# A change to a kernel

A Trainium2 kernel in raw Bass. Each change is traced through the code before it is run; then its result is given, and at the end why.

## The inputs

From the reference program:

~~~python
kernel_name = 'mk_flamingo_gated_d1_seqx_r4_ee61b5'
~~~

The reference program's inputs, by name, type and shape:

~~~text
x: float32 [4, 512, 256]
ctx_1024: float32 [4, 512, 256]
g_xattn: float32 [1]
g_ffn: float32 [1]
L0_xattn_W_proj: float32 [256, 256]
L0_xattn_b_proj: float32 [256]
L0_ffn_Wg: float32 [8, 256]
L0_ffn_W1: float32 [8, 512, 256]
L0_ffn_W2: float32 [8, 512, 256]
L0_ffn_W3: float32 [8, 256, 512]
~~~

## The kernel

This version passes the check below. Parts that the changes do not touch are left out, as marked.

~~~python
from contextlib import ExitStack
import numpy as np
import concourse.bass as bass
from concourse import mybir
F32 = mybir.dt.float32
BF16 = mybir.dt.bfloat16
F16 = mybir.dt.float16
U32 = mybir.dt.uint32
I32 = mybir.dt.int32
ALU = mybir.AluOpType
ACT = mybir.ActivationFunctionType
AX = mybir.AxisListType
P = 128
B, T, D = 4, 512, 256
H, HD, WINDOW = 16, 16, 64
E, FI, TOPK = 8, 512, 2
NTOK = B * T
TPB = T // P
NT = NTOK // P
DB, FB = D // P, FI // P
# ... lines 21 to 24 left out
PARTS = 6 * HD
ROWS = PARTS + 3
GROUP = 4
NG = H // GROUP
SLOTS_OF = (((0, 1, 2), (3, 5), (4,)), ((2, 3, 4), (1, 5), (0,)))
NEG = -1e30
REGION = NTOK + P
NTILES = NTOK * TOPK // P + E - 1
# ... lines 33 to 37 left out
STAGES = (0, 1, 2, 0, 1, 2, 0, 1, 3, 4, 5, 6, 2, 0, 1, 3)
def stage_of(i):
    n = i - E
    before = [m for m in range(n) if STAGES[m] == STAGES[n]]
# ... lines 42 to 56 left out
SHEADS = [(0, 3), (3, 3), (6, 2)]
NS = DB * len(SHEADS)
def max_unit(i):
    half, i = divmod(i, NS * TPB // 2)
# ... lines 61 to 63 left out
def constants():
# ... lines 65 to 67 left out
    for kind in range(3):
# ... lines 69 to 92 left out
    c[:, C_P] = p
    pad = np.zeros((E + SPARE, P, ROW), np.float32)
# ... lines 95 to 116 stand in the diff
            if b + 1 < B and first <= v:
                due = min(NS * TPB, -(-NS * TPB * (v + 1 - first) // (last - first)))
            banks = [("smax", b + 1, u) for u in range(taken, due)]
            taken = due
# ... lines 121 to 133 left out
            elif b > 0:
                steps.append(("pv", b - 1, 4 * NG - 1))
                steps.append(("yout", b - 1, NG - 1))
            steps += banks[2:]
# ... lines 138 to 147 stand in the diff
                    if SCANS[i] == (b, v):
                        steps.append(("wscan", i))
# ... lines 150 to 153 left out
            else:
                steps += {0: [("wturn",)], 1: [("wcast",)]}.get(v, [])
                if 2 <= v < 4 * NG - 1:
# ... lines 157 to 163 stand in the diff
    steps.append(("yout", B - 1, NG - 1))
    b = B - 1
    highs, lows = iter(range(splits, NCHUNKS)), iter(range(splits, NCHUNKS))
    last = ["high", ("yturn", b, NG - 1), "high", ("ynorm", b, NG - 1), ("pturn", b, 0), ("pturn", b, 1), "high", "low", "low",
            ("proj", b, 0), "high", "low", ("proj", b, 1), ("ln2", b), "high", "low", ("xn2", b), "high", "low", ("gturn", b, 0),
            ("gturn", b, 1), "high", ("gate", b, 0), ("gate", b, 1), ("top2", b, 0), ("gates", b, 0), ("rank", b, 0),
            "high", "low", ("scores2", b), ("top2", b, 1), ("gates", b, 1), ("rank", b, 1), ("send", b, 0),
            ("send", b, 1), ("table",)]
    for step in last:
# ... lines 173 to 175 left out
def routed(b, part):
    if b == B - 1:
# ... lines 178 to 193 stand in the diff
        def bank(name, n=1):
            return stack.enter_context(nc.psum_tensor(name, [P, 512 * n], F32))
        def sem(name):
            return stack.enter_context(nc.semaphore(name))
        CF, CB = sb("CF", [P, NCF]), sb("CB", [P, NCB], BF16)
        X = sb("X", [P, NT, D])
        C = sb("C", [P, 2, TPB, D])
        VA = sb("VA", [P, 2, TPB, H, 2 * HD])
        XN = sb("XN", [P, TPB, DB, HD, H // DB])
        PART = sb("PART", [P, 2, 3, DB, T], BF16)
        RES = sb("RES", [P, DB, T])
        QS = sb("QS", [P, 2, H, T], BF16)
        KS = sb("KS", [P, 2, H, T], BF16)
# ... lines 207 to 209 left out
        WRAW = W1S[:, 1:1 + E, :]
        WP, WG, BT = sb("WP", [P, DB, D]), sb("WG", [P, DB, E]), sb("BT", [P, D])
        YS = sb("YS", [P, T])
        YN = sb("YN", [P, TPB, D])
        YR = sb("YR", [P, TPB, GROUP])
# ... lines 215 to 221 stand in the diff
        VE2, RS2 = sb("VE2", [P, TPB]), sb("RS2", [P, TPB])
        GT = sb("GT", [P, 2])
# ... lines 224 to 242 left out
        UP = sb("UP", [P, 3], I32)
        DOWN = sb("DOWN", [P, 3])
# ... lines 245 to 251 stand in the diff
        WF = [W1S[:, :, :].rearrange("p e i -> p (e i)").bitcast(F16),
              KS[:, :, :, :].rearrange("p a h t -> p (a h t)").bitcast(F16),
# ... lines 254 to 268 left out
        PT = [bank("PT0"), bank("PT1")]
        PS = [bank("PS0"), bank("PS1")]
        PK = [bank("PK0"), bank("PK1")]
        PY = bank("PY")
        PM = bank("PM")
        tail = {("pturn", B - 1, 0): PT[0], ("pturn", B - 1, 1): PT[1], ("proj", B - 1, 0): PS[0],
# ... lines 275 to 277 left out
        for half in range(2):
            tail["pturn", B - 2, half] = tail["gturn", B - 2, half] = PT[half]
# ... lines 280 to 289 stand in the diff
        x_in = [sem(f"x_in{b}") for b in range(B)]
        ctx_in_ready = [sem(f"ctx_in{b}") for b in range(B)]
        small_in, pad_in, spare_out = (sem(n) for n in (
            "small_in", "pad_in", "spare_out"))
        ones_in, w_in, cb_in = sem("ones_in"), sem("w_in"), sem("cb_in")
        setup_done, tanh_done, bias_done = sem("setup_done"), sem("tanh_done"), sem("bias_done")
        pool_step, dve_step, act_step = sem("pool_step"), sem("dve_step"), sem("act_step")
        var_ready, rstd_ready, var2_ready, rstd2_ready = (sem(n) for n in (
            "var_ready", "rstd_ready", "var2_ready", "rstd2_ready"))
        ct_in = [sem(f"ct_in{b}") for b in range(B)]
# ... lines 300 to 306 stand in the diff
        k_ready, exp_ready, pv_done = sem("k_ready"), sem("exp_ready"), sem("pv_done")
        y_out = sem("y_out")
        pm_full, pm_free = sem("pm_full"), sem("pm_free")
        xn2_ready, sel_ready, pos_ready, sent = sem("xn2_ready"), sem("sel_ready"), sem("pos_ready"), sem("sent")
        rows_copied = sem("rows_copied")
        diff_ready, ediff_ready = sem("diff_ready"), sem("ediff_ready")
        ends_ready = sem("ends_ready")
        w_raw_in = [sem(f"w_raw_in{e}") for e in range(E)]
        stage_in = [sem(f"stage_in{i}") for i in range(max(STAGES) + 1)]
        w_scanned, w_power, em_ready, scales_ready, w_high, w_low = (sem(n) for n in (
            "w_scanned", "w_power", "em_ready", "scales_ready", "w_high", "w_low"))
        gates_ready = sem("gates_ready")
        xhigh_ready, xlow_ready = sem("xhigh_ready"), sem("xlow_ready")
        table_ready, tile_admitted = sem("table_ready"), sem("tile_admitted")
        xt_in = [sem(f"xt_in{i}") for i in range(4)]
        xg_in = [sem(f"xg_in{i}") for i in range(8)]
        ht_in = [sem(f"ht_in{i}") for i in range(4)]
        f_h1, f_sil, f_h2, f_hs, f_high, f_low, f_y, f_yo = (sem(n) for n in (
            "f_h1", "f_sil", "f_h2", "f_hs", "f_high", "f_low", "f_y", "f_yo"))
        f_gate, f_cross = sem("f_gate"), sem("f_cross")
        x_out, silu_loaded = sem("x_out"), sem("silu_loaded")
        f_added = [sem("f_added0"), sem("f_added1")]
# ... lines 329 to 331 left out
        def raw(i):
            w, e = SPLIT_ORDER[i]
            return WRAW[:, e, :] if w == 0 else STAGE[stage_of(i)[0]]
        def keys_of(t, j):
# ... lines 336 to 358 stand in the diff
            for e in experts:
                row = queue.value_load(PPOS[0:1, e:e + 1], min_val=e * REGION, max_val=e * REGION + NTOK)
                queue.dma_start(xs[bass.ds(row, P), :], PAD[:, e, :]).then_inc(spare_out, 16)
        @block.sync
        def _(sp):
            def load_x(b):
                sp.dma_start(X[:, b * TPB:(b + 1) * TPB, :], x[b * T:(b + 1) * T, :].rearrange(
                    "(t p) d -> p t d", p=P)).then_inc(x_in[b], 16)
            def load_ctx(b):
                sp.dma_start(C[:, b % 2, :, :], ctx_in[b * T:(b + 1) * T, :].rearrange(
                    "(t p) d -> p t d", p=P)).then_inc(ctx_in_ready[b], 16)
            def load_turned(b):
                sp.dma_start(CT[:, :, :], ctx_t[:, :, b * T:(b + 1) * T]).then_inc(ct_in[b], 16)
            load_x(0)
            sp.dma_start(CF[:, :], cst[:, :]).then_inc(const_in, 16)
            load_turned(0)
            sp.dma_start(CB[:, :].bitcast(I32), cstb[:, :]).then_inc(cb_in, 16)
            for step in steps:
                if step[0] == "wload":
                    i = step[1]
                    sp.wait_ge(w_scanned, i - E + 1)
                    sp.dma_start(WRAW[:, i % E], (w2, w3, w1)[i // E][:, i % E].rearrange(
# ... lines 381 to 387 stand in the diff
                    w, e = SPLIT_ORDER[i]
                    if w == 0:
                        continue
                    if i == E:
                        sp.wait_ge(v_ready, B)
                    stage, _, before = stage_of(i)
                    if before is not None:
                        sp.wait_ge(w_low, before + 1)
                    elif stage >= 3:
                        sp.wait_ge(pv_done, 16 * B)
                    sp.dma_start(STAGE[stage], (w1, w2, w3)[w][:, e].rearrange(
# ... lines 399 to 442 stand in the diff
            sp.wait_ge(table_ready, 1)
            sp.wait_ge(sent, 16 * NT * TOPK)
            sp.wait_ge(spare_out, 16 * (1 + E))
            def row_of(j):
                return sp.value_load(TX[0:1, 0, j:j + 1], min_val=0, max_val=(E * REGION + (SPARE - 1) * P))
            def load(j, row):
                sp.dma_start_transpose(XT[:, j % 4, :, :, :].rearrange("p s b t -> p (s b) t"),
                                       xs[bass.ds(row, P), 0:D].bitcast(F16)).then_inc(xt_in[j % 4], 16)
            def turn_h(j):
                if j >= 4:
                    sp.wait_ge(f_y, j - 3)
                sp.wait_ge(f_low, j + 1)
# ... lines 455 to 467 left out
        def _(pool):
            done = [0]
            def chain(ins):
                done[0] += 1
                ins.then_inc(pool_step, 1)
                pool.wait_ge(pool_step, done[0])
# ... lines 474 to 477 left out
            for step in steps:
                kind = step[0]
                if kind == "ln1":
                    b = step[1]
                    pool.wait_ge(var_ready, b + 1)
# ... lines 483 to 502 stand in the diff
                    pool.wait_ge(xn_ready, 4 * (b + 1))
                    pool.wait_ge(bias_done, 1)
# ... lines 505 to 513 left out
                elif kind == "gturn" and step[2] == 1:
                    b = step[1]
                    pool.wait_ge(xlow_ready, b + 1)
                    pool.tensor_copy(XRH[1][:, :, D:2 * D], XRH[0][:, :, D:2 * D]).then_inc(rows_copied, 1)
# ... lines 518 to 528 left out
            def scatter(j):
                before = pool.value_load(TX[0:1, 2, j:j + 1], min_val=16, max_val=16 * NTILES) if j else None
# ... lines 531 to 533 left out
                if j:
                    pool.wait_ge(f_added[(j + 1) % 2], before)
# ... lines 536 to 543 left out
        def _(act):
            for step in steps:
# ... lines 546 to 559 stand in the diff
                    else:
                        act.wait_ge(q_turned, 4 * (b + 1))
# ... lines 562 to 568 stand in the diff
                    act.wait_ge(small_in, 16 * 3)
# ... lines 570 to 576 stand in the diff
                elif kind == "score":
                    b, v, pair = step[1:]
                    kt, n = v % 4, 16 * b + v
# ... lines 580 to 583 left out
                    act.wait_ge(k_ready, 2 * n + pair + 1)
# ... lines 585 to 588 left out
                elif kind == "yout":
                    b, g = step[1:]
# ... lines 591 to 597 stand in the diff
                    act.wait_ge(xn2_ready, 4 * (b + 1))
                    nc.scalar.activation(XRH[k][:, :, 0:D], XN2, ACT.Copy, scale=X_SCALE).then_inc(xhigh_ready, 1)
                elif kind == "whigh":
# ... lines 601 to 604 left out
                    if i == E:
                        act.wait_ge(k_ready, 32 * (B - 1))
                    if i == 2 * E:
                        act.wait_ge(k_ready, 32 * B)
# ... lines 609 to 657 left out
        def _(dve):
            done = [0]
            use = [0]
# ... lines 661 to 690 left out
            for step in steps:
# ... lines 692 to 702 left out
                elif kind == "xn":
# ... lines 704 to 706 left out
                    if b:
                        dve.wait_ge(q_turned, 4 * b)
                    for t in range(TPB):
                        nc.vector.tensor_scalar(
                            XN[:, t, :, :, :], X[:, 4 * b + t, :].rearrange("p (h b c) -> p b c h", b=DB, h=H // DB),
                            MV[:, b, t, 0:1], RS[:, b, t:t + 1], ALU.subtract, ALU.mult).then_inc(xn_ready, 1)
# ... lines 713 to 719 stand in the diff
                        dve.wait_ge(parts_ready[1 - side], 2 * b + 2 * side)
                    one, two, three = (PART[:, side, part, :, :] for part in range(3))
# ... lines 722 to 727 left out
                    nc.vector.tensor_copy(two, RES[:, :, :]).then_inc(parts_ready[side], 1)
                    dve.wait_ge(parts_ready[side], 2 * b + 1)
                    nc.vector.tensor_tensor(three, RES[:, :, :], two, ALU.subtract).then_inc(parts_ready[side], 1)
# ... lines 731 to 749 left out
                elif kind == "mturn":
# ... lines 751 to 754 left out
                    nc.vector.tensor_copy(MT[:, b % 2, :], PM[0:3 * H, 0:T // 2].bitcast(BF16)
                                          ).then_inc(pm_free, 1)
                elif kind == "ynorm":
# ... lines 758 to 771 stand in the diff
                elif kind == "proj":
                    b, half = step[1:]
# ... lines 774 to 776 left out
                    nc.vector.scalar_tensor_tensor(
                        out=X[:, i:i + 2, :], in0=bank_of(step)[:, :].rearrange("p (t d) -> p t d", t=2), scalar=TG[:, 0:1],
                        in1=X[:, i:i + 2, :], op0=ALU.mult, op1=ALU.add).then_inc(pm_free, 1)
                    dve.wait_ge(pm_free, use[0])
# ... lines 781 to 787 left out
                    chain(last)
                    nc.vector.tensor_scalar(VE2[:, :], MV2[:, :, 1], EPS, None, ALU.add).then_inc(var2_ready, 1)
# ... lines 790 to 796 stand in the diff
                        nc.vector.tensor_scalar(XN2[:, t, :], X[:, 4 * b + t, :], MV2[:, t, 0:1],
                                                RS2[:, t:t + 1], ALU.subtract, ALU.mult).then_inc(xn2_ready, 1)
                elif kind == "wscan":
                    i = step[1]
                    dve.wait_ge(w_raw_in[i % E], 16 * (i // E + 1))
# ... lines 802 to 840 left out
                elif kind in ("gate", "scores2"):
                    if kind == "scores2":
                        step = ("gate", B - 1, 1)
                    b, half = step[1:]
# ... lines 845 to 923 left out
            def gate(j):
# ... lines 925 to 933 left out
            for j in range(NTILES + 3):
                if j < NTILES:
                    product(j)
                    gate(j)
                if j >= 3:
# ... lines 939 to 950 stand in the diff
            idle = {("pv", B - 1, 4 * NG - 1): (3, PK[0]), ("yturn", B - 1, NG - 1): (3, PK[0]),
                    ("pturn", B - 1, 1): (3, PK[0]), ("proj", B - 1, 1): (26, PK[0]), ("gturn", B - 1, 1): (3, PS[0])}
            pe.wait_ge(const_in, 16)
            for before, step in zip([None] + steps, steps + [None]):
# ... lines 955 to 958 left out
                kind = step[0]
                if kind == "qturn":
# ... lines 961 to 968 stand in the diff
                            last = nc.tensor.transpose(PT[blk][:, t * P:(t + 1) * P],
                                                       XN[:, t, blk, :, :].rearrange("p c h -> p (c h)"), ident)
                        last.then_inc(q_turned, 1)
                elif kind == "smax":
                    b, (t, heads) = step[1], max_unit(step[2])
                    if step == ("smax", 0, 0):
                        pe.wait_ge(cb_in, 16)
# ... lines 976 to 986 stand in the diff
                    i = NS * TPB * b + step[2]
                    nh = len(heads)
                    bank_, taken = max_bank(i)
                    if taken > 0:
                        pe.wait_ge(max_taken, taken)
# ... lines 992 to 1003 left out
                                                    start=False, stop=True, skip_group_check=True)
                    last.then_inc(s_ready, 1)
# ... lines 1006 to 1023 stand in the diff
                    b, v, pair = step[1:]
                    g, kt, n = v // 4, v % 4, 16 * b + v
# ... lines 1026 to 1031 left out
                    if n >= 1:
                        pe.wait_ge(exp_ready, 2 * n + pair - 1)
                    bank_ = PK[pair][:, 0:2 * w].rearrange("p (h q) -> p h q", h=2)
                    nc.tensor.matmul(bank_, ident_b,
# ... lines 1036 to 1042 stand in the diff
                    last.then_inc(k_ready, 1)
                elif kind == "pv":
                    b, v = step[1:]
                    g, kt, n = v // 4, v % 4, 16 * b + v
                    lo, hi, _ = queries_of(kt)
                    pe.wait_ge(exp_ready, 2 * n + 2)
                    if v == 0:
                        pe.wait_ge(v_ready, b + 1)
                        if b == 0:
                            pe.wait_ge(setup_done, 4)
                    if kt == 0 and n > 0:
# ... lines 1054 to 1082 stand in the diff
                            c = (t * DB + blk) * P
                            last = nc.tensor.transpose(bank_of(step)[:, c:c + P], src[:, blk * P:(blk + 1) * P], ident)
                    last.then_inc(pm_full, 1)
# ... lines 1086 to 1097 stand in the diff
                            last = nc.tensor.matmul(bank_of(step)[:, t * n:(t + 1) * n], ts_of(step)[:, t, blk, :], w[:, blk, :],
                                                    start=(blk == 0), stop=(blk == DB - 1))
                    last.then_inc(pm_full, 1)
                elif kind == "rank":
# ... lines 1102 to 1111 stand in the diff
                    nc.tensor.matmul(bank_[:, 0:n], CB[:, C_ONE:C_ONE + P],
                                     AC[:, t0:t1, :].rearrange("p t e -> p (t e)"),
# ... lines 1114 to 1118 left out
            def products(bank_, turned, blocks, w, e, n, done):
# ... lines 1120 to 1124 left out
                last.then_inc(done, 1)
# ... lines 1126 to 1134 left out
            def hidden(j, r, e):
                pe.wait_ge(xt_in[r % 4], 4 * (j - r % 4) + 16)
                products(P1[r % 2], XT[:, r % 4], DB, 0, e, FI, f_h1)
                products(P2[r % 2], XT[:, r % 4], DB, 1, e, FI, f_h2)
# ... lines 1139 to 1145 stand in the diff
            pe.wait_ge(w_low, NCHUNKS)
            first = [expert(j) for j in range(3)]
# ... lines 1148 to 1206 left out
~~~

## The check

Each version is built for the chip and then run in the instruction-level simulator with its race detector on. The run must end, and the outputs must be finite and agree with the reference within bounds. A version can fail by a data race, a semaphore race, a deadlock, NaN or inf, wrong values, a read of memory that it has not written, or a refusal by the build. The simulator fills memory that was never written with NaN and refuses most reads of bytes that still belong to an earlier tile. The race detector takes semaphore waits and drains, with what follows from them, as order. Queue order serves between TensorE's matmuls and transposes, except in the row-tile case below; on another engine it does not order a compute instruction's write after an earlier compute instruction's read, whatever the distance. It also counts as data races, when nothing orders them, two engines on one PSUM bank and 32-partition quadrant, reads included; two matmuls from different row tiles of one tiling mode into one bank and quadrant; and two Pool instructions in which different Q7 cores both read or both write the same 16 partitions, the cores being counted from each operand's start partition. A wait on an engine's compute instruction covers its earlier compute instructions. Most reads of SBUF or PSUM bytes last written under another tensor's name are refused, padding included.

## Change 1, to the kernel above

~~~diff
--- before.py
+++ after.py
@@ -95,22 +95,28 @@
     spare = np.maximum(np.arange(E + SPARE) - E + 1, 0)
     pad[:, :, D] = (NTOK + spare[:, None] * P + p[None, :]).astype(np.int32).view(np.float32)
     return c, np.ascontiguousarray(cb), pad
-SCAN_UNIT = ((10, 11, 12, 13, 14, 15), (0, 0, 1, 1, 2, 2, 3, 3, 4), (0, 0, 1, 1, 2, 2, 3, 3, 4))
+SCAN_UNIT = ((8, 9, 10, 11, 12, 13, 14, 15), (2, 6, 11, 12, 13, 14, 14, 15), (2, 4, 6, 7, 9, 10, 12, 13))
 SCANS = [(b, v) for b, units in enumerate(SCAN_UNIT) for v in units]
-PREPARE = {2: ["ln1"], 12: ["xn"], 13: ["kpart1", "qturn", "xbias"], 14: ["ksplit", "qpart1"], 15: ["qsplit"]}
+PREPARE = ({7: ["kpart1", "ln1"], 8: ["ksplit", "xn"], 9: ["qturn", "xbias"], 10: ["qpart1"], 11: ["qsplit"], 12: ["even"]},
+           {4: ["kpart1", "ln1"], 5: ["ksplit", "xn"], 8: ["qturn"], 9: ["qpart1"], 10: ["qsplit"], 11: ["even"],
+            12: ["xbias"]})
+def heads_of(g):
+    first = DB * GROUP * (g % 2) + g // 2
+    return range(first, first + DB * GROUP - 1, DB)
 def prepare(b, names):
-    made = {"kpart1": ("part1", b, 0), "ksplit": ("split", b, 0), "qpart1": ("part1", b, 1), "qsplit": ("split", b, 1)}
+    made = {"even": ("stack", b, 0), "kpart1": ("part1", b, 0), "ksplit": ("split", b, 0), "qpart1": ("part1", b, 1), "qsplit": ("split", b, 1)}
     return [made.get(name, (name, b)) for name in names]
 def schedule():
-    steps = [("ln1", 0), ("xn", 0), ("qturn", 0), ("part1", 0, 0), ("split", 0, 0), ("stack", 0, 0), ("part1", 0, 1),
-             ("split", 0, 1), ("stack", 0, 1), ("vcopy", 0), ("part1", 1, 0), ("split", 1, 0), ("stack", 1, 0)]
-    steps += [("smax", 0, u) for u in range(NS * TPB)]
-    steps += [("mrow", 0), ("mturn", 0), ("ln1", 1), ("xn", 1), ("bias",)]
-    second = {1: [("qturn", 1)], 2: [("part1", 1, 1), ("split", 1, 1), ("stack", 1, 1), ("vcopy", 1)], 4: [("xbias", 0)],
-              6: [("xbias", 1)]}
+    steps = [("ln1", 0), ("xn", 0), ("qturn", 0), ("part1", 0, 0), ("split", 0, 0), ("part1", 0, 1), ("split", 0, 1),
+             ("stack", 0, 0), ("part1", 1, 0), ("split", 1, 0), ("vcopy", 0)]
+    smax = [("smax", 0, u) for u in range(NS * TPB)]
+    steps += smax[0:10] + [("ln1", 1)] + smax[10:]
+    steps += [("mrow", 0), ("mturn", 0), ("xn", 1), ("qturn", 1), ("part1", 1, 1), ("split", 1, 1), ("stack", 1, 0),
+              ("stack", 1, 1), ("bias",)]
+    second = {4: [("vcopy", 1), ("xbias", 0)], 6: [("xbias", 1)]}
     splits = 0
     for b in range(B):
-        first, last = (6, 13) if b == 0 else (5, 13)
+        first, last = (5, 13) if b == 0 else (0, 12)
         taken = 0
         for v in range(4 * NG):
             due = taken
@@ -138,10 +144,10 @@
             if b > 0:
                 steps += post(b - 1, v)
             if 2 <= b + 1 < B and v == 0:
-                steps += [("stack", b + 1, 0), ("stack", b + 1, 1), ("vcopy", b + 1)]
+                steps += [("stack", b + 1, 1), ("vcopy", b + 1)]
             if b + 1 < B and v == last - 1:
                 steps.append(("mrow", b + 1))
-            if b + 1 < B and v == last:
+            if b + 1 < B and v == 13:
                 steps.append(("mturn", b + 1))
             if b < B - 1:
                 for i in range(NCHUNKS):
@@ -157,7 +163,7 @@
                     steps.append(("whigh", splits))
                     splits += 1
             if b + 2 < B:
-                steps += prepare(b + 2, PREPARE.get(v, []))
+                steps += prepare(b + 2, PREPARE[b].get(v, []))
             if b == 0:
                 steps += second.get(v, [])
     steps.append(("pv", B - 1, 4 * NG - 1))
@@ -178,16 +184,24 @@
         return TPB // 2 * part, TPB // 2 * (part + 1), b + part
     return 0, TPB, b
 def post(b, v):
-    steps = [[], [("yturn", b, NG - 1), ("ynorm", b, NG - 1)], [("pturn", b, 0)], [("proj", b, 0), ("pturn", b, 1)],
-             [("proj", b, 1)], [("ln2", b)], [("xn2", b)], [("gturn", b, 0)], [("gate", b, 0)], [("gturn", b, 1)],
-             [("gate", b, 1)], [("top2", b, 0)], [("rank", b, 0), ("gates", b, 0), ("send", b, 0)]]
+    steps = [[], [("yturn", b, NG - 1), ("ynorm", b, NG - 1)], [("pturn", b, 0), ("pturn", b, 1)],
+             [("proj", b, 0), ("proj", b, 1)], [("ln2", b)], [("xn2", b)], [("gturn", b, 0), ("gturn", b, 1)],
+             [("gate", b, 0), ("gate", b, 1)], [("top2", b, 0)], [("rank", b, 0), ("gates", b, 0), ("send", b, 0)]]
+    if b == B - 2:
+        steps = [[], [("yturn", b, NG - 1), ("ynorm", b, NG - 1)], [("pturn", b, 0)], [("proj", b, 0), ("pturn", b, 1)],
+                 [("proj", b, 1)], [("ln2", b)], [("xn2", b)], [("gturn", b, 0)], [("gate", b, 0)], [("gturn", b, 1)],
+                 [("gate", b, 1)], [("top2", b, 0)], [("rank", b, 0), ("gates", b, 0), ("send", b, 0)]]
     return steps[v] if v < len(steps) else []
 def build(nc, x, ctx_in, ctx_t, g_xattn, g_ffn, wp, bp, wg, w1, w2, w3, cst, cstb, pad, ones, out, xs):
     steps = schedule()
-    pm_use = {}
+    pm_use, freed = {}, {}
+    counts = {"pm_free": 0, "ts_ready": 0}
     for step in steps:
         if step[0] in ("wturn", "wcast", "mturn", "yturn", "pturn", "proj", "gturn", "gate", "rank"):
             pm_use[step] = len(pm_use) + 1
+            by = "ts_ready" if step[0] in ("pturn", "gturn") and step[1] < B - 2 else "pm_free"
+            counts[by] += 1
+            freed[step] = counts[by]
     with ExitStack() as stack:
         def sb(name, shape, dt=F32):
             return stack.enter_context(nc.sbuf_tensor(name, shape, dt))
@@ -215,7 +229,7 @@
         TS = sb("TS", [P, 2, DB, P])
         XR = sb("XR", [P, TPB, TOPK, ROW])
         XRH = [XR[:, :, k, 0:D].bitcast(F16) for k in range(TOPK)]
-        XN2 = XN[:, :, :, :, :].rearrange("p t b c h -> p t (b c h)")
+        XN2 = sb("XN2", [P, TPB, D])[:, :, :]
         ST1, MV = sb("ST1", [P, TPB, 6]), sb("MV", [P, B, TPB, 2])
         ST2, MV2 = sb("ST2", [P, TPB, 6]), sb("MV2", [P, TPB, 2])
         VE, RS, HALF = sb("VE", [P, 2, TPB]), sb("RS", [P, B, TPB]), sb("HALF", [P, TPB])
@@ -245,7 +259,8 @@
         PPOS = sb("PPOS", [1, E], I32)
         CNT, TIL, END = sb("CNT", [P, E]), sb("TIL", [P, E], I32), sb("END", [P, E])
         TILF, ONE8 = sb("TILF", [P, E]), sb("ONE8", [P, E])
-        PAST, BEF = sb("PAST", [1, NTILES, E]), sb("BEF", [1, NTILES, E])
+        late = XN[0:1, :, :, :, :].rearrange("p t b c h -> p (t b c h)")
+        PAST, BEF = (late[:, NTILES * E * i:NTILES * E * (i + 1)].rearrange("p (j e) -> p j e", e=E) for i in range(2))
         TE, TB, TR = sb("TE", [1, NTILES]), sb("TB", [1, NTILES]), sb("TR", [1, NTILES])
         TX, TN = sb("TX", [1, 3, NTILES], I32), sb("TN", [1, NTILES], I32)
         XG = sb("XG", [P, NTILES, 2])
@@ -280,10 +295,16 @@
             tail["proj", B - 2, half] = tail["gate", B - 2, half] = PS[half]
         tail_ts = [TS, RES[:, :, :].rearrange("p b t -> p (b t)")[:, 0:2 * D].rearrange(
             "p (t b q) -> p t b q", t=2, b=DB)]
+        turns = {}
+        for b in range(B - 2):
+            turns["pturn", b, 0] = turns["proj", b, 1] = turns["gturn", b, 1] = PT[0]
+            turns["pturn", b, 1] = turns["gturn", b, 0] = turns["gate", b, 1] = PT[1]
         def bank_of(step):
-            return tail.get(step, PM)
+            return tail.get(step, turns.get(step, PM))
         def ts_of(step):
-            return tail_ts[step[2]] if step in tail else TS
+            if step[1] >= B - 2:
+                return tail_ts[step[2]]
+            return TS if step[2] == 0 else C[:, step[1] % 2, 0:2, :].rearrange("p t (b q) -> p t b q", b=DB)
         P1, P2 = [PT[0], PS[0]], [PT[1], PS[1]]
         PYO = [PY, PM]
         const_in = sem("const_in")
@@ -300,7 +321,8 @@
         xn_ready, q_turned, v_ready, x_biased = sem("xn_ready"), sem("q_turned"), sem("v_ready"), sem("x_biased")
         part1_ready = [sem("k_part1_ready"), sem("q_part1_ready")]
         parts_ready = [sem("k_parts_ready"), sem("q_parts_ready")]
-        stack_in, half_in = [sem("k_stack_in"), sem("q_stack_in")], sem("q_half_in")
+        stack_in = [[sem("k_even_in"), sem("k_odd_in")], [sem("q_even_in"), sem("q_odd_in")]]
+        first_in, ts_ready = sem("k_first_in"), sem("ts_ready")
         s_ready, max_taken = sem("s_ready"), sem("max_taken")
         mrow_ready = sem("mrow_ready")
         mrow_in = [sem("mrow_in0"), sem("mrow_in1")]
@@ -336,23 +358,23 @@
             lo = P * t + QUAD * j - WINDOW
             return max(0, -lo), min(BAND, T - lo), lo
         def max_bank(i):
-            return (PS + PT)[i % 4], i - 3
+            return PS[i % 2], i - 1
         def queries_of(kt):
             lo, hi = max(0, P * kt - WINDOW), min(T, P * kt + P + WINDOW)
             return lo, hi, lo - (P * kt - WINDOW)
-        def stack_part(queue, b, side, part, slots, half=None):
+        def stack_part(queue, b, side, part, slots, half):
             if part == 0:
                 queue.wait_ge(part1_ready[side], b + 1)
             else:
                 queue.wait_ge(parts_ready[side], 2 * b + part)
-            into, taken = (KS, QS)[side][:, b % 2, :, :], PART[:, side, part, :, :]
-            done = stack_in[side] if half != 0 else half_in
             for slot in slots:
-                if half is None:
-                    queue.dma_start(into[slot:PARTS:PARTS // HD].rearrange("p h t -> p (h t)"),
-                                    taken.rearrange("p b t -> p (b t)")).then_inc(done, 16)
-                else:
-                    queue.dma_start(into[slot:PARTS:PARTS // HD, half:H:DB, :], taken[:, half, :]).then_inc(done, 16)
+                queue.dma_start((KS, QS)[side][slot:PARTS:PARTS // HD, b % 2, half:H:DB, :],
+                                PART[:, side, part, half, :]).then_inc(stack_in[side][half], 16)
+        def stacks_landed(engine, b, side, half):
+            if side == 0:
+                engine.wait_ge(first_in, 96)
+            if side == 1 or b > 0:
+                engine.wait_ge(stack_in[side][half], 96 * (b + side))
         def pad_rows(queue, experts):
             queue.wait_ge(pad_in, 16)
             queue.wait_ge(ends_ready, 1)
@@ -381,7 +403,8 @@
                         "p b i -> p (b i)")).then_inc(w_raw_in[i % E], 16)
                 elif step[0] == "wturn":
                     for side in range(2):
-                        sp.wait_ge(stack_in[side], 96 * B)
+                        for half in range(2):
+                            stacks_landed(sp, B - 1, side, half)
                     sp.dma_start(PAD[:, :, :], pad[0:E].rearrange("e p r -> p e r")).then_inc(pad_in, 16)
                 elif step[0] == "whigh":
                     i = step[1]
@@ -399,44 +422,58 @@
                         "p b i -> p (b i)")).then_inc(stage_in[stage], 16)
                 if step[0] == "split" and step[2] == 0 and step[1] + 1 < B:
                     b = step[1]
-                    if b > 0:
+                    if b > 1:
                         sp.wait_ge(parts_ready[0], 2 * b + 1)
                         load_turned(b + 1)
-                elif step == ("stack", 0, 1):
+                elif step == ("stack", 0, 0):
+                    for part, slots in enumerate(SLOTS_OF[0]):
+                        if part == 0:
+                            sp.wait_ge(part1_ready[0], 1)
+                        else:
+                            sp.wait_ge(parts_ready[0], part)
+                        for slot in slots:
+                            sp.dma_start(KS[slot:PARTS:PARTS // HD, 0, :, :].rearrange("p h t -> p (h t)"),
+                                         PART[:, 0, part, :, :].rearrange("p b t -> p (b t)")).then_inc(first_in, 16)
                     for half in range(2):
                         for part, slots in enumerate(SLOTS_OF[1]):
                             if part:
                                 stack_part(sp, 0, 1, part, slots, half)
-                    load_x(1)
                     sp.wait_ge(parts_ready[0], 1)
                     load_turned(1)
+                    load_x(1)
                     load_ctx(0)
                     sp.dma_start(KS[PARTS:ROWS, :, :, :].rearrange("p a h t -> p (a h t)").bitcast(I32), ones
                                  ).then_inc(ones_in, 16)
                     sp.dma_start(GT[:, 0:1], g_xattn.partition_broadcast(P)).then_inc(small_in, 16)
                     sp.dma_start(GT[:, 1:2], g_ffn.partition_broadcast(P)).then_inc(small_in, 16)
                     sp.dma_start(BT[:, :], bp.partition_broadcast(P)).then_inc(small_in, 16)
+                    for half in range(2):
+                        for part, slots in enumerate(SLOTS_OF[0]):
+                            stack_part(sp, 1, 0, part, slots, half)
                 elif step[0] == "stack":
-                    b, side = step[1:]
+                    b, half = step[1:]
                     if b >= 2:
-                        sp.wait_ge(k_ready, 32 * (b - 1))
-                    for part, slots in enumerate(SLOTS_OF[side]):
-                        stack_part(sp, b, side, part, slots)
-                    if (b, side) == (1, 0):
+                        sp.wait_ge(k_ready, 32 * (b - 2) + 16 * (half + 1))
+                    for side in range(1 if b == 1 else 0, 2):
+                        for part, slots in enumerate(SLOTS_OF[side]):
+                            stack_part(sp, b, side, part, slots, half)
+                    if (b, half) == (1, 1):
+                        load_x(2)
+                        load_turned(2)
                         load_ctx(1)
-                        load_x(2)
+                        for e in range(E):
+                            sp.dma_start(WRAW[:, e], w2[:, e].rearrange("p b i -> p (b i)")).then_inc(w_raw_in[e], 16)
                         sp.dma_start(WP[:, :, :], wp).then_inc(w_in, 16)
                         sp.dma_start(WG[:, :, :], wg).then_inc(w_in, 16)
-                    if (b, side) == (1, 1):
-                        for e in range(E):
-                            sp.dma_start(WRAW[:, e], w2[:, e].rearrange("p b i -> p (b i)")).then_inc(w_raw_in[e], 16)
                         for later in range(3, B):
                             load_x(later)
+                        sp.wait_ge(v_ready, 1)
+                        load_ctx(2)
                         sp.dma_start(xs[E * REGION:E * REGION + SPARE * P, :],
                                      pad[E:E + SPARE].rearrange("e p r -> (e p) r")).then_inc(spare_out, 16)
                 elif step[0] == "mturn":
                     b = step[1]
-                    if b + 2 < B:
+                    if 0 < b and b + 2 < B:
                         sp.wait_ge(v_ready, b + 1)
                         load_ctx(b + 2)
             pad_rows(sp, range(E // 2))
@@ -483,20 +520,21 @@
                     pool.tensor_tensor(RS[:, b, :], VE[:, b % 2, :], HALF[:, :], ALU.pow).then_inc(rstd_ready, 1)
                 elif kind == "vcopy":
                     b = step[1]
+                    pool.wait_ge(ctx_in_ready[b], 16)
                     if b == 0:
                         pool.memset(VA[:, :, :, :, HD:2 * HD], 1.0).then_inc(setup_done, 1)
-                    pool.wait_ge(ctx_in_ready[b], 16)
                     if b >= 2:
                         pool.wait_ge(pv_done, 16 * (b - 1))
                     pool.tensor_copy(VA[:, b % 2, :, :, 0:HD], C[:, b % 2, :, :].rearrange(
                         "p t (h c) -> p t h c", h=H)).then_inc(v_ready, 1)
-                elif step == ("split", 1, 0):
-                    pool.wait_ge(part1_ready[0], 2)
-                    pool.wait_ge(parts_ready[1], 2)
+                elif kind == "split" and step[2] == 0 and step[1] > 0:
+                    b = step[1]
+                    pool.wait_ge(part1_ready[0], b + 1)
+                    pool.wait_ge(parts_ready[1], 2 * b)
                     one, two, three = (PART[:, 0, part, :, :] for part in range(3))
                     chain(pool.tensor_tensor(RES[:, :, :], CT[:, :, :], one, ALU.subtract))
                     pool.tensor_copy(two, RES[:, :, :]).then_inc(parts_ready[0], 1)
-                    pool.wait_ge(parts_ready[0], 3)
+                    pool.wait_ge(parts_ready[0], 2 * b + 1)
                     pool.tensor_tensor(three, RES[:, :, :], two, ALU.subtract).then_inc(parts_ready[0], 1)
                 elif kind == "xbias":
                     b = step[1]
@@ -546,14 +584,14 @@
                 kind = step[0]
                 if kind in ("pturn", "gturn") and step[1] < B - 2:
                     act.wait_ge(pm_full, pm_use[step])
-                    nc.scalar.activation(TS[:, :, :, :], PM[:, :].rearrange("p (t b q) -> p t b q", t=2, b=DB),
-                                         ACT.Copy).then_inc(pm_free, 1)
+                    if step[2] == 1:
+                        act.wait_ge(v_ready, step[1] + 3)
+                    nc.scalar.activation(ts_of(step)[:, :, :, :], bank_of(step)[:, :].rearrange(
+                        "p (t b q) -> p t b q", t=2, b=DB), ACT.Copy).then_inc(ts_ready, 1)
                 if kind == "part1":
                     b, side = step[1:]
-                    if b:
-                        act.wait_ge(stack_in[side], 96 * b)
-                    if (b, side) == (1, 1):
-                        act.wait_ge(half_in, 96)
+                    for half in range(2 if b else 0):
+                        stacks_landed(act, b - 1, side, half)
                     if side == 0:
                         act.wait_ge(ct_in[b], 16)
                         nc.scalar.activation(PART[:, 0, 0, :, :], CT[:, :, :], ACT.Copy).then_inc(part1_ready[0], 1)
@@ -562,7 +600,7 @@
                         for blk in range(DB):
                             last = nc.scalar.activation(PART[:, 1, 0, blk, :], PT[blk][:, :], ACT.Copy)
                         last.then_inc(part1_ready[1], 1)
-                elif step == ("stack", 0, 1):
+                elif step == ("stack", 0, 0):
                     for half in range(2):
                         stack_part(act, 0, 1, 0, SLOTS_OF[1][0], half)
                 elif kind == "mrow" and step[1] == 0:
@@ -570,7 +608,7 @@
                     nc.scalar.activation(TG[:, :], GT[:, :], ACT.Tanh).then_inc(tanh_done, 1)
                 elif kind == "mturn":
                     b = step[1]
-                    act.wait_ge(pm_free, pm_use[step])
+                    act.wait_ge(pm_free, freed[step])
                     if b >= 2:
                         act.wait_ge(k_ready, 32 * (b - 1))
                     act.dma_start(QS[PARTS:ROWS, b % 2, :, :], MT[:, b % 2, :]).then_inc(mrow_in[b % 2], 16)
@@ -591,7 +629,7 @@
                     act.wait_ge(pv_done, 16 * b + 4 * g + 4)
                     if b + g > 0:
                         before = 4 * b + g - 1
-                        act.wait_ge(pm_free, pm_use["yturn", before // NG, before % NG])
+                        act.wait_ge(pm_free, freed["yturn", before // NG, before % NG])
                     nc.scalar.activation(YS[:, :], PY[:, :], ACT.Copy).then_inc(y_out, 1)
                 elif kind == "gturn":
                     b, k = step[1:]
@@ -713,7 +751,7 @@
                 elif kind == "bias":
                     dve.wait_ge(tanh_done, 1)
                     nc.vector.tensor_scalar(BT[:, :], BT[:, :], TG[:, 0:1], None, ALU.mult).then_inc(bias_done, 1)
-                elif kind == "split" and step != ("split", 1, 0):
+                elif kind == "split" and (step[2] == 1 or step[1] == 0):
                     b, side = step[1:]
                     dve.wait_ge(part1_ready[side], b + 1)
                     if 2 * b + side:
@@ -758,14 +796,13 @@
                     b, g = step[1:]
                     pm_used()
                     y = PM[:, :].rearrange("p (t h c) -> p t h c", t=TPB, h=GROUP)
+                    own = YN[:, :, :].rearrange("p t (k e c) -> p t k e c", e=DB, c=HD)[
+                        :, :, GROUP * (g % 2):GROUP * (g % 2 + 1), g // 2, :]
                     chain(nc.vector.reciprocal(YR[:, :, :], y[:, :, :, HD]))
                     nc.vector.tensor_tensor(
-                        YN[:, :, g * 64:(g + 1) * 64].rearrange("p t (h c) -> p t h c", h=GROUP),
-                        y[:, :, :, 0:HD], YR[:, :, :].unsqueeze(3).to_broadcast([P, TPB, GROUP, HD]),
+                        own, y[:, :, :, 0:HD], YR[:, :, :].unsqueeze(3).to_broadcast([P, TPB, GROUP, HD]),
                         ALU.mult).then_inc(pm_free, 1)
-                elif kind in ("pturn", "gturn") and step[1] < B - 2:
-                    use[0] += 1
-                elif kind in ("pturn", "gturn"):
+                elif kind in ("pturn", "gturn") and step[1] >= B - 2:
                     pm_used()
                     nc.vector.tensor_copy(ts_of(step)[:, :, :, :], bank_of(step)[:, :].rearrange("p (t b q) -> p t b q", t=2, b=DB)
                                           ).then_inc(pm_free, 1)
@@ -790,7 +827,6 @@
                 elif kind == "xn2":
                     b = step[1]
                     dve.wait_ge(rstd2_ready, b + 1)
-                    dve.wait_ge(q_turned, 4 * min(b + 3, B))
                     if b >= 1:
                         dve.wait_ge(sent, 16 * TOPK * TPB * b)
                     for t in range(TPB):
@@ -939,12 +975,11 @@
                     gated(j - 3)
         @block.tensor
         def _(pe):
-            use, last_use = [0], [0]
-            def pm_take():
+            last_use = [0]
+            def pm_take(step):
                 if last_use[0]:
                     pe.wait_ge(pm_free, last_use[0])
-                use[0] += 1
-                last_use[0] = use[0]
+                last_use[0] = freed[step]
             def keep_warm(n, bank_=PY):
                 for _ in range(n):
                     nc.tensor.matmul(bank_[:, :], ident_b, CB[:, 0:512], start=True, stop=True)
@@ -961,8 +996,9 @@
                     b = step[1]
                     if b:
                         pe.wait_ge(parts_ready[1], 2 * b - 1)
-                    if b:
-                        pe.wait_ge(max_taken, NS * TPB * b)
+                    if b >= 3:
+                        pe.wait_ge(ts_ready, freed["gturn", b - 3, 1])
+                        pe.wait_ge(pm_free, freed["gate", b - 3, 1])
                     for t in range(TPB):
                         pe.wait_ge(xn_ready, 4 * b + t + 1)
                         for blk in range(DB):
@@ -976,11 +1012,11 @@
                         keep_warm(6)
                         pe.wait_ge(parts_ready[1], 2)
                         keep_warm(10)
-                        pe.wait_ge(half_in, 96)
-                    if step[2] == 0:
-                        pe.wait_ge(stack_in[0], 96 * (b + 1))
-                    if step[2] == (0 if b else NS * TPB // 2):
-                        pe.wait_ge(stack_in[1], 96 * (b + 1))
+                    if step[2] % (NS * TPB // 2) == 0:
+                        for side in range(2):
+                            stacks_landed(pe, b, side, step[2] // (NS * TPB // 2))
+                    if b == 0:
+                        keep_warm(1)
                     mask = CB[:, C_MS + BAND * (0 if t == 0 else 2 if t == TPB - 1 else 1):][:, 0:BAND]
                     left = 2 * QUAD if t == 0 else QUAD
                     right = BAND - (2 * QUAD if t == TPB - 1 else QUAD)
@@ -1006,18 +1042,18 @@
                 elif kind == "mturn":
                     b = step[1]
                     pe.wait_ge(mrow_ready, b + 1)
-                    pm_take()
+                    pm_take(step)
                     for t in range(TPB):
                         last = nc.tensor.transpose(PM[0:3 * H, 64 * t:64 * (t + 1)].bitcast(BF16),
                                                    MS[:, t, :, :].rearrange("p a h -> p (a h)"), ident_b)
                     last.then_inc(pm_full, 1)
                 elif kind == "wturn":
                     pe.wait_ge(w_power, 1)
-                    pm_take()
+                    pm_take(step)
                     nc.tensor.transpose(PM[0:3, 0:P], WE[:, :].bitcast(F32), ident).then_inc(pm_full, 1)
                 elif kind == "wcast":
                     pe.wait_ge(em_ready, 1)
-                    pm_take()
+                    pm_take(step)
                     nc.tensor.matmul(PM[:, 0:3], CF[0:3, F_ONE:F_ONE + P], DG[:, :], start=True,
                                      stop=True).then_inc(pm_full, 1)
                 elif kind == "score":
@@ -1036,7 +1072,7 @@
                                      CB[:, C_MT + c0:C_MT + c0 + w].unsqueeze(1).to_broadcast([P, 2, w]),
                                      start=True, stop=False, skip_group_check=True)
                     for h in range(2):
-                        hh = GROUP * g + 2 * pair + h
+                        hh = heads_of(g)[2 * pair + h]
                         last = nc.tensor.matmul(bank_[:, h, :], KS[0:ROWS, b % 2, hh, kt * P:(kt + 1) * P],
                                                 QS[0:ROWS, b % 2, hh, lo:hi], start=False, stop=(h == 1),
                                                 skip_group_check=True)
@@ -1054,29 +1090,28 @@
                         pe.wait_ge(y_out, 4 * b + g)
                     for h in range(GROUP):
                         last = nc.tensor.matmul(PY[QUAD * h:QUAD * (h + 1), lo:hi],
-                                                VA[:, b % 2, kt, GROUP * g + h, :],
+                                                VA[:, b % 2, kt, heads_of(g)[h], :],
                                                 PR[:, n % P_BUFS, h, 0:hi - lo], start=(kt == 0),
                                                 stop=(kt == TPB - 1), skip_group_check=True)
                     last.then_inc(pv_done, 1)
                 elif kind == "yturn":
                     b, g = step[1:]
                     pe.wait_ge(y_out, 4 * b + g + 1)
-                    pm_take()
+                    pm_take(step)
                     for t in range(TPB):
                         last = nc.tensor.transpose(PM[:, P * t:P * (t + 1)], YS[:, P * t:P * (t + 1)], ident)
                     last.then_inc(pm_full, 1)
                 elif kind in ("pturn", "gturn"):
                     b, half = step[1:]
                     if kind == "pturn":
-                        pe.wait_ge(pm_free, pm_use["yturn", b, NG - 1])
-                    elif b == B - 1:
-                        pe.wait_ge(xn2_ready, 4 * b + 2 * half + 2)
+                        pe.wait_ge(pm_free, freed["yturn", b, NG - 1])
+                        if b + 2 < B:
+                            pe.wait_ge(parts_ready[1], 2 * (b + 2) + 1)
                     else:
-                        pe.wait_ge(xn2_ready, 4 * (b + 1))
-                    if step in tail:
-                        use[0] += 1
-                    else:
-                        pm_take()
+                        pe.wait_ge(xn2_ready, 4 * b + (2 * half + 2 if b == B - 1 else 4))
+                        if b < B - 2:
+                            pe.wait_ge(ts_ready, freed["pturn", b, 1])
+                            pe.wait_ge(pm_free, freed["proj", b, 1])
                     for t in range(2):
                         src = YN[:, 2 * half + t, :] if kind == "pturn" else XN2[:, 2 * half + t, :]
                         for blk in range(DB):
@@ -1086,12 +1121,10 @@
                 elif kind in ("proj", "gate"):
                     if step in (("proj", 0, 0), ("gate", 0, 0)):
                         pe.wait_ge(w_in, 32)
-                    if step in tail:
-                        use[0] += 1
-                        turn = ("pturn" if kind == "proj" else "gturn", step[1], step[2])
-                        pe.wait_ge(pm_free, pm_use[turn])
-                    else:
-                        pm_take()
+                    turn = ("pturn" if kind == "proj" else "gturn", step[1], step[2])
+                    pe.wait_ge(ts_ready if step[1] < B - 2 else pm_free, freed[turn])
+                    if bank_of(step) is PM and step not in tail:
+                        pm_take(step)
                     w, n = (WP, D) if kind == "proj" else (WG, E)
                     for t in range(2):
                         for blk in range(DB):
@@ -1102,10 +1135,8 @@
                     t0, t1, before = routed(*step[1:])
                     bank_, n = bank_of(step), (t1 - t0) * E
                     pe.wait_ge(sel_ready, before + 1)
-                    if step in tail:
-                        use[0] += 1
-                    else:
-                        pm_take()
+                    if step not in tail:
+                        pm_take(step)
                     nc.tensor.matmul(bank_[:, 0:n], CB[:, C_UP:C_UP + P],
                                      AB[:, t0:t1, :].rearrange("p t e -> p (t e)"),
                                      start=True, stop=False, skip_group_check=True)
@@ -1139,7 +1170,7 @@
             def outputs(j, r, e):
                 pe.wait_ge(ht_in[r % 4], 4 * (j - r % 4) + 16)
                 output_products(PYO[r % 2], HT[r % 4], e)
-            pe.wait_ge(pm_free, use[0])
+            pe.wait_ge(pm_free, counts["pm_free"])
             pe.wait_ge(table_ready, 1)
             pe.wait_ge(sent, 16 * NT * TOPK)
             keep_warm(8)
~~~

### Trace

1. The hunks in order.
- Schedule tables: `SCAN_UNIT`, `PREPARE`, `heads_of`, the prologue, and the `smax`/`mrow`/`mturn` slots.
- Stack order: `("stack", b, 1)` at v=0, with "even" made earlier.
- `post` is shortened for b < B-2. `freed` and `counts` split the count between `pm_free` and `ts_ready`.
- `XN2` gets its own tensor, and `PAST`/`BEF` become views of `XN`.
- `turns` puts pturn, gturn and half 1 of proj and gate on PT[0]/PT[1]. `ts_of` gives half 1 the first half of `C[:, b % 2]`.
- Semaphores: `stack_in[side][half]`, `first_in`, `ts_ready`.
- `max_bank` goes from four banks to PS only. `stack_part` and `stacks_landed` work by half.
- SP loads are reordered. Pool takes every `split(b,0)` with b > 0. ACT writes the turned tiles.
- DVE: `ynorm` columns are permuted and `use[0] += 1` is dropped. PE waits are changed and heads are permuted.

2. Heads. `heads_of(0)` = 0,2,4,6; g=1 gives 8,10,12,14; g=2 gives 1,3,5,7; g=3 gives 9,11,13,15. In `own`, `p t (k e c)` puts head 2k+e at column 16(2k+e). For g=1, k runs 4..7 with e=0, giving heads 8..14. This agrees with both the score and pv operands.

3. Is the stack of b=2 even heads safe over b=0? `sp.wait_ge(k_ready, 32 * (b - 2) + 16 * (half + 1))` gives 16 for half 0. Each v adds two increments, so 16 means v 0..7, the even groups. Half 1 waits for 32. For b=3 the values are 48 and 64. These agree with the groups.

4. Stack counts. Side 1 of b=0: SP moves parts 1 and 2 (3 slots), ACT moves part 0 (3 slots), so each half gets 6*16 = 96. Side 0 of b=0 goes to `first_in` with six full DMAs, 96. For b=1, side 0 is moved inside `("stack",0,0)` and side 1 by `("stack",1,0)` and `("stack",1,1)`. `96 * (b + side)` gives 96 for (1,0) and 192 for (1,1). The next batch's DMA on a semaphore needs a new `part1`, which ACT holds behind `stacks_landed`, so increments of two batches do not mix.

5. Deadlock in the prologue? SP's stack(0,0) waits on `parts_ready[0]` 1 and 2, then loads CT(1). ACT's part1(1,0) needs `first_in` 96, `q` 96 (its own three DMAs per half plus SP's) and `ct_in[1]`, all issued before SP waits on `part1_ready[0]` 2. Pool's split(1,0) needs `parts_ready[1]` 2 from DVE split(0,1). No cycle. Pool's vcopy(0) follows that split and needs ctx 0, loaded in the same SP block before the wait.

6. CT and RES. `load_turned(2)` follows SP's `parts_ready[0] >= 4`, so CT(1) has been read. `load_turned(3)` waits for 5. Pool split(b,0) waits for `parts_ready[1] >= 2b`, and DVE split(b,1) waits for the other side, so RES alternates.

7. PT banks. qturn(2) waits for `parts_ready[1] >= 3`, i.e. split(1,1) has read PT; smax no longer uses PT. pturn(0,*) waits for 5, so split(2,1) has read. proj(0,1) enters PT[0] after `ts_ready` of pturn(0,1), which covers pturn(0,0). gturn(0,0) on PT[1] waits for the same value, and gturn(0,1) on PT[0] waits for `pm_free` of proj(0,1). gate(0,1) on PT[1] waits for gturn(0,1). qturn(3), at b=1 v=8, waits for gturn(0,1) and gate(0,1); these stand at v=6 and v=7. All ordered.

8. smax banks: unit i on PS[i%2] waits for `max_taken >= i-1`, the reader of unit i-2. Correct.

9. Does DVE still wait correctly on `pm_full`? PE increments it for turns too, while DVE stops counting early turns in `use[0]`. The printed `dve.wait_ge(pm_free, use[0])` after proj wants the new count. Whether `pm_used` waits for `pm_full` by `use[0]` or by `pm_use[step]` is left out. In the tail DVE takes `rank(b,0)` before the deferred `scores2` and sets `step = ("gate", B - 1, 1)`, while PE does gate 1 before rank 0; this favours a lookup by step. Left open.

10. Views of `XN`: `PAST` and `BEF` need 2*39*8 = 624 elements of 1024, so they fit. The new `XN2` costs 4096 B and the two removed tensors give back 2496 B. The growth is small; the total cannot be formed.

11. TS half 0: ACT's gturn(b,0) waits for `pm_full`, incremented by PE after proj(b,0); matmuls complete in program order, so the old TS has been read.

12. C as the second turned tile. pturn(1,1), at b=2 v=2, is written by ACT into `C[:, 1, 0:2]` after `act.wait_ge(v_ready, step[1] + 3)` = 4. PE reads it in proj(1,1); ACT writes it again for gturn(1,1) at v=6 and PE reads it in gate(1,1) at v=7. Who else writes C after `v_ready` 4? For b=0 the value is 3, and ctx(2) has been consumed. There is no ctx load after ctx(3).

13. There is another user of that signal, unchanged: at whigh i=E SP does `sp.wait_ge(v_ready, B)` and then DMAs raw weights into `STAGE[stage]`, stages 0 and 1 with `before` None. Vcopy reads C, so `v_ready` at B announces that C is free. The sizes fit too: one stage is DB*FI = 1024 fp32, C is 2048 (two stages). Stages 3..6 wait for `pv_done` 64, and VA has 4096 elements, four stages. The line that defines STAGE is left out, but these guards and sizes point to C as stages 0 and 1.

14. If so, does anything order SP's load after gate(1,1)? Take SP's waits before it. wload goes up to i=23 and needs `w_scanned` 16, reached at (1,15) with 8+8 scans. stack(3,1) needs `k_ready` 64, the end of b=1. wturn needs the stacks of b=3 landed. Whigh steps with w == 0 only `continue`. `v_ready` 4 comes from vcopy(3), at b=2 v=0, after `pv_done` 32. None concerns work at b=2 v 2..7. SP can issue the loads there, while ACT writes and PE reads `C[:, 1, 0:2]`. Being late in the step list does not delay SP.

15. For `C[:, 0]` the same test closes: gate(0,1) is before pv(1,15) on PE, and `pv_done` 32 stands behind `v_ready` 4. Only batch 1's half-1 tile is exposed.

16. Weighing. Stacks, heads, PT and PS are ordered. The leading fault is step 14: a weight DMA into the staging area against ACT's and PE's use of C for b=1, unordered on every schedule if STAGE lies over C, as the wait on `v_ready` implies. Second is the hidden `pm_used` of step 9, which would also show as a race. The forecast is a data race, with the STAGE definition as the remaining doubt.

Verdict before the run: it fails with a data race (chance of passing: 32 in 100).

### Result

The version failed with a data race.

~~~text
RaceCondition: Single-core race (core 0)
WRITE(C) without proper synchronization with prior op READ(C) which is PE instruction #1536, but this WRITE is only synchronized with PE instructions through #1413. The current op is SDMA packets on HWDGE queue of SP (qSPDynamicHW) engines 0,1,2,3,4,5,6,7,8,9,10,11,12,13,14,15 (#131 on engine 0).
Prior Instruction I-6641 :  PE Matmult wait:S[ts_ready]>=6 out=[dt.float32@PT0_set:[[512, 128], [1, 256]]] in=[dt.float32@WP_set:[[512, 128], [1, 256]], dt.float32@C_set+1024:[[2048, 128], [1, 128]]] start_tensor_calc=True stop_tensor_calc=False tile_size=(128, 128) tile_position=(0, 0) 
Current Instruction I-257 :  SP DMACopy out=[dt.float32@C_set+1024:[[2048, 128], [1, 1024]]] in=[dt.float32@w2_set+1024:[[8192, 128], [1, 1024]]] queue=qSPDynamicHW mode=Copy oob_is_err=True cce_op=AluOpType.bypass single_packet=False ant_dge_precooked=True  update:S[stage_in1]+=16
~~~

## Trying a fix

Step 14 found it: SP's `w2` load (`stage_in1`) writes C from element 1024, where `proj(1,1)`, the PE read behind `ts_ready` 6, takes its turned tile. `v_ready` B precedes that use; SP needs the end of `gate(1,1)`.

~~~diff
--- before.py
+++ after.py
@@ -414,4 +414,5 @@
                     if i == E:
                         sp.wait_ge(v_ready, B)
+                        sp.wait_ge(pm_free, freed["gate", B - 3, 1])
                     stage, _, before = stage_of(i)
                     if before is not None:
~~~

DVE frees gate(1,1) after PE's last read of `C[:, 1, 0:2]`, and PE had waited for ACT's writes, so all three accesses precede the load. Every first staged load follows this wait on SP. The gate stands at b=2 v=7; the loads likely fall in b=3, so no cycle is seen. `freed` matches the waits of qturn(3). The remaining risk is a later fault in the tail, where DVE's `pm_used` and its gate and rank order are left out. Chance of passing: 77 in 100.

The patched version passed the check.

The run confirms that the race on C is gone and that no later fault stops the check; the patched version was not run on a chip. The patch cures the fault: the new wait holds SP until PE has read the last turned tile there. The accesses to `C[:, 1, 0:2]` that it orders are four, not three: ACT's writes for pturn(1,1) and gturn(1,1), and PE's reads in proj(1,1) and gate(1,1). The whole first `STAGE` load waits, so stage 0, whose part of C step 15 finds already ordered, can no longer start before gate(1,1). The added order could be confined to the load of stage 1.

## Why change 1 failed

The rule that decides is that a wait orders only what stands before the increments it counts. The fourth `v_ready` increment comes from vcopy(3), and nothing orders the turns of b=1 before it. This follows from the code, and the message agrees.

Before the change the same wait sufficed: early turns went to TS, and vcopy was C's last user.

The Trainium skill's DMA page leaves ordering to semaphore waits, so a chip could project or gate with weight bytes; not run there.

The trace in hindsight. The forecast was right. Steps 12 to 14 decided it.

Step 5 is false: "ACT's part1(1,0) needs `first_in` 96, `q` 96". Called with side 0, `stacks_landed(act, b - 1, side, half)` waits for `first_in` 96 alone; the q stacks hold part1(1,1).

Steps 13 and 14 rested on the left-out STAGE definition. The message settles that stage 1 is C[:, 1]; stage 0 stays inferred. Step 9 rested on the hidden `pm_used`; the patched version leaves that code unchanged, so its suspected fault does not fail the check. Step 10's open space total is settled too, since the repair allocates nothing.

To carry over. When a change reuses a buffer after its old last reader, find every later writer that takes that reader's semaphore as permission, here the weight loads behind `v_ready`, and test whether it is also ordered after the new readers and writers.
